# A change to a kernel

A Trainium2 kernel in raw Bass. Each change is traced through the code before it is run; then its result is given, and at the end why.

## The inputs

From the reference program:

~~~python
kernel_name = 'mk_flamingo_gated_d4_seqx_r8_6b99dd'
~~~

The reference program's inputs, by name, type and shape:

~~~text
x: float32 [8, 256, 128]
ctx_1024: float32 [8, 512, 128]
itok_BxS_8_8191: int32 [8, 256]
itok_BxS2_1_8191: int32 [8, 512]
mask_BxSxS2_if1: int32 [8, 256, 512]
mask_SxS2_bk0: bool [256, 512]
mask_BxS2_bk1: bool [8, 512]
g_xattn: float32 [4]
g_ffn: float32 [4]
L0_xattn_Wq: float32 [128, 128]
L0_xattn_bq: float32 [128]
L0_xattn_Wk: float32 [128, 128]
L0_xattn_bk: float32 [128]
L0_xattn_Wv: float32 [128, 128]
L0_xattn_bv: float32 [128]
L0_xattn_Wo: float32 [128, 128]
L0_xattn_bo: float32 [128]
L0_ffn_Wg: float32 [128, 8]
L0_ffn_W1: float32 [8, 128, 512]
L0_ffn_b1: float32 [8, 512]
L0_ffn_W2: float32 [8, 512, 128]
L0_ffn_b2: float32 [8, 128]
L1_xattn_w_query: float32 [128, 16, 64]
L1_xattn_b_query: float32 [16, 1, 64]
L1_xattn_w_value: float32 [128, 16, 64]
L1_xattn_b_value: float32 [16, 1, 64]
L1_xattn_w_key: float32 [128, 16, 64]
L1_xattn_b_key: float32 [16, 1, 64]
L1_xattn_w_projection: float32 [16, 128, 64]
L1_xattn_b_projection: float32 [1, 128]
L1_ffn_rhs: float32 [128, 128]
L2_xattn_W_q: float32 [128, 128]
L2_xattn_W_k: float32 [128, 128]
L2_xattn_W_v: float32 [128, 128]
L2_xattn_W_o: float32 [128, 128]
L2_ffn_router_W: float32 [128, 15]
L2_ffn_router_b: float32 [15]
L2_ffn_sW1: float32 [128, 128]
L2_ffn_sb1: float32 [128]
L2_ffn_sW2: float32 [128, 128]
L2_ffn_sb2: float32 [128]
L2_ffn_eW1: float32 [15, 128, 128]
L2_ffn_eb1: float32 [15, 128]
L2_ffn_eW2: float32 [15, 128, 128]
L2_ffn_eb2: float32 [15, 128]
L3_xattn_Wq: float32 [128, 128]
L3_xattn_bq: float32 [128]
L3_xattn_Wk: float32 [128, 128]
L3_xattn_bk: float32 [128]
L3_xattn_Wv: float32 [128, 128]
L3_xattn_bv: float32 [128]
L3_xattn_Wo: float32 [128, 128]
L3_xattn_bo: float32 [128]
L3_ffn_weight: float32 [128, 128]
L3_ffn_bias: float32 [128]
~~~

## The kernel

This version passes the check below. Parts that the changes do not touch are left out, as marked.

~~~python
from contextlib import ExitStack
import numpy as np
import concourse.bass as bass
from concourse import mybir
P = 128
B, S, S2, D = 8, 256, 512, 128
NTILE = B * S // P
QT = S // P
KT = S2 // P
CHUNK = 512
NCHUNK = B * S // CHUNK
HEADS = 16
BIG = 2.0 ** 100
# ... lines 14 to 16 left out
I32 = mybir.dt.int32
U8 = mybir.dt.uint8
# ... lines 19 to 22 left out
class Phase:
    used = []
    def __init__(self, nc, name):
        self.nc, self.name, self.stack = nc, name, ExitStack()
    def __enter__(self):
        self.stack.__enter__()
        return self
    def __exit__(self, *exc):
        return self.stack.__exit__(*exc)
    def sb(self, name, shape, dt=F32):
        return self.stack.enter_context(self.nc.sbuf_tensor(f"{self.name}_{name}", shape, dt))
    def ps(self, name, shape, dt=F32):
        return self.stack.enter_context(self.nc.psum_tensor(f"{self.name}_{name}", shape, dt))
    def sem(self, name):
        handle = self.nc.alloc_semaphore(f"{self.name}_{name}")
        Phase.used.append(handle)
        return handle
    @staticmethod
    def clear_used(nc):
        nc.clear_and_free_semaphores(Phase.used)
        nc.all_engine_barrier()
        Phase.used.clear()
    def block(self):
        return self.nc.Block(no_gpsimd_drain=True)
class Resident:
    pass
def load_phase(nc, io, res):
    with Phase(nc, "load") as ph:
        loaded, gates_in, gates_done = ph.sem("loaded"), ph.sem("gates_in"), ph.sem("gates_done")
# ... lines 52 to 55 left out
            def _(sp):
                sp.dma_start(raw_gates[:, 0:4], io["g_xattn"].partition_broadcast(P)).then_inc(gates_in, 16)
                sp.dma_start(raw_gates[:, 4:8], io["g_ffn"].partition_broadcast(P)).then_inc(gates_in, 16)
                sp.dma_start(res.ident[:], io["c_ident"]).then_inc(loaded, 16)
                sp.dma_start(res.X[:], io["x"].rearrange("(t p) d -> p t d", p=P)).then_inc(loaded, 16)
                sp.wait_ge(loaded, 32)
            @block.scalar
            def _(act):
                act.wait_ge(gates_in, 32)
                act.activation(res.gates[:], raw_gates[:], ACT.Tanh).then_inc(gates_done, 1)
                act.wait_ge(gates_done, 1)
            @block.vector
            def _(dve):
                dve.memset(res.ones[:], 1.0).then_inc(ones_done, 1)
                dve.memset(res.onesb[:], 1.0).then_inc(ones_done, 1)
                dve.wait_ge(loaded, 32)
                dve.tensor_copy(res.identb[:], res.ident[:]).then_inc(cast_done, 1)
                dve.wait_ge(cast_done, 1)
                dve.wait_ge(ones_done, 2)
def norm_phase(nc, io, res, name, transposed=True):
# ... lines 76 to 113 left out
            def _(act):
                act.wait_ge(var_done, 1)
                act.activation(std[:], var_eps[:], ACT.Sqrt).then_inc(std_done, 1)
                if transposed:
                    for c in range(NCHUNK):
                        act.wait_ge(turned, c + 1)
                        act.copy(res.xnT[:, c * CHUNK:(c + 1) * CHUNK], psT[c % 2][:]).then_inc(copied, 1)
                    act.wait_ge(copied, NCHUNK)
# ... lines 122 to 134 left out
        stored = ph.sem("stored")
        with ph.block() as block:
            @block.sync
            def _(sp):
                sp.dma_start(io["out"].rearrange("(t p) d -> p t d", p=P), res.X[:]).then_inc(stored, 16)
                sp.wait_ge(stored, 16)
# ... lines 141 to 144 left out
    scale = 1.0 / float(np.sqrt(L0_E))
# ... lines 146 to 150 left out
        ctxT = ph.sb("ctxT", [P, NTILE, P, 2])
# ... lines 152 to 157 left out
        wq = ph.sb("wq", [P, D])
        wkv = ph.sb("wkv", [P, 2 * D])
        bq = ph.sb("bq", [P, D])
# ... lines 161 to 163 left out
        w_in, ctx_in = ph.sem("w_in"), [ph.sem(f"ctx_in{i}") for i in range(4)]
        q_ready, kv_ready, q_out, kv_out = ph.sem("q_ready"), ph.sem("kv_ready"), ph.sem("q_out"), ph.sem("kv_out")
        n_w = 7
# ... lines 167 to 195 left out
            def _(dve):
                dve.wait_ge(w_in, 16 * n_w)
                dve.wait_ge(ctx_in[0], 32)
                for t in range(NTILE):
                    dve.wait_ge(q_ready, t + 1)
                    dve.tensor_tensor(Q[:, t, :], psQ[t % 2][:, 0:D], bq[:], ALU.add).then_inc(q_out, 1)
                    dve.wait_ge(kv_ready, t + 1)
                    dve.tensor_tensor(K[:, t], psKV[t % 2][:, :, 0:D], bkv[:, :, 0:D], ALU.add).then_inc(kv_out, 1)
                    dve.tensor_tensor(V[:, t], psKV[t % 2][:, :, D:2 * D], bkv[:, :, D:2 * D], ALU.add).then_inc(kv_out, 1)
# ... lines 205 to 228 left out
        parts = [ph.sb(f"parts{i}", [P, 3, CHUNK], BF16) for i in range(2)]
        psG = [ph.ps(f"psG{i}", [P, 4, D]) for i in range(2)]
        psB = ph.ps("psB", [P, HEADS])
        psR = ph.ps("psR", [1, D])
        psK = [ph.ps(f"psK{i}", [P, CHUNK]) for i in range(2)]
        w_in, folded, fold_copied = ph.sem("w_in"), ph.sem("folded"), ph.sem("fold_copied")
# ... lines 235 to 237 left out
        n_w = 10
# ... lines 239 to 258 left out
                def step(v, b, first=False, last=False):
                    weighted(v - 1, 1 - b)
                    if not last:
                        pool.wait_ge(add_done, v)
                        products(v + 1, 1 - b)
                    subtract(v, b)
# ... lines 265 to 387 left out
def project_out(nc, io, res, ph, O, wo_name, bo_name, gate):
    wo = ph.sb("wo", [P, D])
    bo = ph.sb("bo", [1, D])
    OT = [ph.sb(f"OT{i}", [P, CHUNK]) for i in range(2)]
    psT = [ph.ps(f"psT{i}", [P, CHUNK]) for i in range(2)]
    psY = [ph.ps(f"psY{i}", [P, CHUNK]) for i in range(2)]
    w_in, turned, copied, projected, added = (ph.sem(n) for n in ("w_in", "turned", "copied", "projected", "added"))
    with ph.block() as block:
        @block.sync
        def _(sp):
            sp.dma_start(wo[:], io[wo_name]).then_inc(w_in, 16)
            sp.dma_start(bo[:], io[bo_name].unsqueeze(0)).then_inc(w_in, 16)
# ... lines 400 to 421 left out
        def _(act):
            for c in range(NCHUNK):
                act.wait_ge(turned, c + 1)
                if c >= 2:
                    act.wait_ge(projected, c - 1)
                act.copy(OT[c % 2][:], psT[c % 2][:]).then_inc(copied, 1)
        @block.vector
        def _(dve):
            for c in range(NCHUNK):
                dve.wait_ge(projected, c + 1)
# ... lines 432 to 442 stand in the diff
        b2 = ph.sb("b2", [E, D])
        hT = [ph.sb(f"hT{i}", [P, HC, CHUNK]) for i in range(2)]
        cT = ph.sb("cT", [E, NTILE, P])
        psH = [ph.ps(f"psH{i}", [P, CHUNK]) for i in range(HB)]
        psY = [ph.ps(f"psY{i}", [P, 4, D]) for i in range(2)]
        w_in = [ph.sem(f"w_in{i}") for i in range(2)]
# ... lines 449 to 451 left out
        with ph.block() as block:
            @block.sync
            def _(sp):
                def load(e, b):
                    ds = bass.ds(e, 1)
                    sp.dma_start(w1[b][:], w1_dram[ds].rearrange("o p h -> p (o h)")).then_inc(w_in[b], 16)
                    sp.dma_start(w2[b][:], w2_dram[ds].rearrange("o (c p) d -> p (o c) d", p=P)).then_inc(w_in[b], 16)
                    sp.dma_start(b1[b][:], biases[ds].rearrange("o p c -> p (o c)")).then_inc(w_in[b], 16)
# ... lines 460 to 533 left out
            def _(dve):
# ... lines 535 to 542 left out
                for c in range(NCHUNK):
                    dve.wait_ge(b2_made, c + 1)
# ... lines 545 to 550 stand in the diff
        wg = ph.sb("wg", [P, E])
        bg = ph.sb("bg", [P, E])
        iota = ph.sb("iota", [P, E])
# ... lines 554 to 562 left out
        w_in, logits, biased, topped, shifted, exped, summed, inverted, normed = (
            ph.sem(n) for n in ("w_in", "logits", "biased", "topped", "shifted", "exped", "summed", "inverted", "normed"))
# ... lines 565 to 568 left out
            def _(sp):
                sp.dma_start(wg[:], io[w_name]).then_inc(w_in, 16)
                sp.dma_start(iota[:], io["c_iota"][0:E].partition_broadcast(P)).then_inc(w_in, 16)
                if b_name:
                    sp.dma_start(bg[:], io[b_name].partition_broadcast(P)).then_inc(w_in, 16)
            @block.tensor
            def _(pe):
                pe.wait_ge(w_in, 48 if b_name else 32)
                for t in range(NTILE):
                    last = pe.matmul(psL[:, t, :], res.xnT[:, t * P:(t + 1) * P], wg[:], start=True, stop=True)
                last.then_inc(logits, 1)
            @block.scalar
            def _(act):
                act.wait_ge(shifted, 1)
                act.activation(prob[:], prob[:], ACT.Exp).then_inc(exped, 1)
# ... lines 584 to 616 left out
    E, H, capacity = 8, 512, 256
    wide = [P, NTILE, E]
    with Phase(nc, "f0") as outer:
        combine = outer.sb("combine", [P, E, NTILE])
        def keep_by_capacity(ph, prob, val, onehot):
            tri = ph.sb("tri", [P, P])
# ... lines 623 to 633 left out
                def _(sp):
                    sp.dma_start(tri[:], io["c_tri"]).then_inc(tri_in, 16)
# ... lines 636 to 675 left out
def layer2_experts(nc, io, res):
    E, top_k = 15, 3
    with Phase(nc, "f2") as outer:
        combine = outer.sb("combine", [P, E + 1, NTILE])
        def chosen(ph, prob, val, onehot):
            mask = ph.sb("mask", [P, NTILE, E])
            step = ph.sem("step")
            with ph.block() as block:
                @block.vector
                def _(dve):
                    dve.tensor_copy(combine[:, 0, :], res.gates[:, 6:7].to_broadcast([P, NTILE])).then_inc(step, 1)
                    dve.tensor_tensor(mask[:], onehot[:, 0], onehot[:, 1], ALU.add).then_inc(step, 1)
                    dve.wait_ge(step, 2)
                    dve.tensor_tensor(mask[:], mask[:], onehot[:, 2], ALU.add).then_inc(step, 1)
                    dve.wait_ge(step, 3)
                    dve.scalar_tensor_tensor(combine[:, 1:, :].rearrange("p e t -> p t e"), mask[:], res.gates[:, 6:7], prob[:],
# ... lines 692 to 698 stand in the diff
COMBOS = ((0, 0), (0, 1), (0, 2), (1, 0), (1, 1), (2, 0))
COMBO_ROWS = len(COMBOS) * PAIR_ROWS
RING = 3
V_COLS = 32
SLOT = HEAD_E + 1
QUAD = 4
QUADS = HEADS // QUAD
HALF = HEADS // 2
class LayerTwo:
    name, weights, keys, q_bias = "a2", "L2", 0, False
    scale = 1.0 / float(np.sqrt(HEAD_E))
    gate, sink, slopes = 2, 1.0, True
class LayerThree:
# ... lines 712 to 866 stand in the diff
        max_rest = ph.sb("max_rest", [HALF * QT, P])
        max_parts = [ph.sb(f"max_parts{i}", [HALF * QT, 3, P], BF16) for i in range(2)]
        probs = [ph.sb(f"probs{i}", [P, KT, S]) for i in range(2 * QUAD)]
# ... lines 870 to 873 left out
        junk = [ph.sb(f"junk{i}", [P, S2], BF16) for i in range(2)]
        carrier = [ph.sb(f"carrier{i}", [P, 1]) for i in range(2)]
        if cfg.slopes:
# ... lines 877 to 888 stand in the diff
        max_turned, max_split = ph.sem("max_turned"), ph.sem("max_split")
# ... lines 890 to 893 left out
        back_turned, back_copied, projected, added = (ph.sem(n) for n in ("back_turned", "back_copied", "projected", "added"))
# ... lines 895 to 897 left out
        def steps(eng, step):
# ... lines 899 to 903 left out
            step(B, B % RING, 0)
# ... lines 905 to 940 stand in the diff
                maxima(B - 1, (B - 1) % RING, 1)
# ... lines 942 to 948 stand in the diff
                        pool.tensor_scalar(madd[r][:], mask_i[r][:], 0.0, -BIG, ALU.is_equal, ALU.mult).then_inc(masked, 1)
                        pool.tensor_scalar(maddT[r][:], maskT_i[r][:], 0.0, -BIG, ALU.is_equal, ALU.mult).then_inc(masked, 1)
                    else:
                        pool.tensor_copy(padT_now[r][:], padT[:, bass.ds(u, 1), :].rearrange("p o k -> p (o k)")).then_inc(pad_taken, 1)
                        pool.tensor_tensor(madd[r][:], tri[:], pad[:, bass.ds(u, 1), :].to_broadcast([P, QT, S2]), ALU.mult).then_inc(pad_mixed, 1)
# ... lines 954 to 961 left out
                with pool.Fori(1, 2) as i:
                    for r in range(RING):
                        masks(RING * i + r, r, i, False)
                for u in range(2 * RING, B):
# ... lines 966 to 971 stand in the diff
                        for g in range(2):
                            n = t * 2 + g
                            last = pe.transpose(psX[:, n * P:(n + 1) * P], OT[:, g, t * P:(t + 1) * P], res.ident[:])
# ... lines 975 to 980 left out
                def project(u):
                    pe.wait_ge(back_copied, u + 1)
# ... lines 983 to 988 stand in the diff
                def maximum(v, r, h, t, first):
                    n = QT * h + t
                    if not (first and n < 2):
                        pe.wait_ge(max_read, v * HEADS * QT + n - 1)
# ... lines 993 to 1071 left out
                turn_back(B - 1)
# ... lines 1073 to 1078 stand in the diff
                def copy_back(u):
                    act.wait_ge(back_turned, u + 1)
                    act.copy(AT[:], psX[:, 0:S]).then_inc(back_copied, 1)
# ... lines 1082 to 1102 left out
                steps(act, step)
                read_out(B - 1)
# ... lines 1105 to 1110 stand in the diff
                    dve.tensor_scalar(den[:], turned[:, :, :, HEAD_E:2 * SLOT:SLOT], cfg.sink, None, ALU.add).then_inc(den_done, 1)
# ... lines 1112 to 1118 left out
                def add(u):
# ... lines 1120 to 1129 left out
                def split_max(v, half):
                    done = (2 * v + half) * n_split
                    dve.wait_ge(max_turned, 2 * v + half + 1)
                    m, parts = psX[0:HALF * QT, 0:P], max_parts[half]
                    dve.tensor_scalar(parts[:, 0, :], m, -1.0, None, ALU.mult).then_inc(max_split, 1)
                    dve.wait_ge(max_split, done + 1)
                    dve.scalar_tensor_tensor(max_rest[:], m, -1.0, parts[:, 0, :], ALU.mult, ALU.subtract).then_inc(max_split, 1)
                    dve.wait_ge(max_split, done + 2)
                    dve.tensor_copy(parts[:, 1, :], max_rest[:]).then_inc(max_split, 1)
                    dve.wait_ge(max_split, done + 3)
                    dve.tensor_tensor(parts[:, 2, :], max_rest[:], parts[:, 1, :], ALU.subtract).then_inc(max_split, 1)
# ... lines 1141 to 1147 stand in the diff
                        if take_exp and s == MAX_SLOTS[1]:
# ... lines 1149 to 1164 left out
WIDE_E = 64
WIDE_V = HEADS * WIDE_E
W_PAIRS = HEADS // 2
VC = WIDE_V // CHUNK
def layer1_attention(nc, io, res):
    halves = 2
    with Phase(nc, "a1") as ph:
        max_scr = nc.dram_tensor("a1_max", [RING, HEADS * QT, P], BF16).ap()
        G, q_bias, wv, wo, bias_row = res.G, res.q_bias, res.wv1, res.wo1, res.bias_row1
        cT = [ph.sb(f"cT{i}", [P, S2]) for i in range(RING)]
        cTb = [ph.sb(f"cTb{i}", [P, S2], BF16) for i in range(RING)]
        q_op = [ph.sb(f"q_op{i}", [P, HEADS, S]) for i in range(RING)]
        q_b = [ph.sb(f"q_b{i}", [P, S], BF16) for i in range(4)]
        values = [ph.sb(f"values{i}", [P, KT, WIDE_V]) for i in range(RING)]
# ... lines 1179 to 1186 left out
        psM = [ph.ps(f"psM{i}", [P, S2]) for i in range(2)]
# ... lines 1188 to 1190 left out
        psY = ph.ps("psY", [P, CHUNK])
        loaded = [ph.sem(f"loaded{i}") for i in range(RING)]
        cast, zeroed, q_cast = ph.sem("cast"), ph.sem("zeroed"), ph.sem("q_cast")
# ... lines 1194 to 1201 left out
        projected, added = ph.sem("projected"), ph.sem("added")
# ... lines 1203 to 1212 left out
        with ph.block() as block:
            @block.sync
            def _(sp):
                def load(u, r):
                    sp.dma_start(cT[r][:], io["ctxT"][:, bass.ds(u * S2, S2)]).then_inc(loaded[r], 16)
# ... lines 1218 to 1379 left out
            def _(dve):
# ... lines 1381 to 1389 left out
                def step(v, r, turn, inner=False):
# ... lines 1391 to 1394 left out
                    for s in range(HEADS):
# ... lines 1396 to 1407 left out
                        if take_max and s == MAX_SLOT:
# ... lines 1409 to 1411 left out
                            dve.tensor_scalar(max_b[:], psY[0:HEADS * QT, 0:P], -1.0, None, ALU.mult).then_inc(max_cast, 1)
# ... lines 1413 to 1416 left out
ROUND = 1.5 * 2.0 ** 23
# ... lines 1418 to 1423 stand in the diff
        wq = ph.sb("wq", [P, D], BF16)
# ... lines 1425 to 1432 left out
        psY = [ph.ps(f"psY{i}", [P, 4, D]) for i in range(2)]
        w_in, step, w_turned, w_copied = (ph.sem(n) for n in ("w_in", "step", "w_turned", "w_copied"))
        rounded, turned, copied, made, scaled, added = (ph.sem(n) for n in ("rounded", "turned", "copied", "made", "scaled", "added"))
        with ph.block() as block:
# ... lines 1437 to 1442 stand in the diff
                dve.wait_ge(step, 1)
# ... lines 1444 to 1471 left out
                for c in range(NCHUNK):
                    dve.wait_ge(made, c + 1)
                    for k in range(4):
                        t = 4 * c + k
                        dve.scalar_tensor_tensor(tmp[k % 2][:], psY[c % 2][:, k, :], x_gate[:, t:t + 1], col_scale[:],
# ... lines 1477 to 1482 stand in the diff
                pe.wait_ge(rounded, 1)
                for c in range(NCHUNK):
# ... lines 1485 to 1502 left out
            def _(act):
# ... lines 1504 to 1509 stand in the diff
        w_abs, w_mean, w_low, x_abs, x_scale, x_inv, out_scale = (
# ... lines 1511 to 1513 left out
        wq = ph.sb("wq", [P, D], BF16)
        bias = ph.sb("bias", [P, D])
# ... lines 1516 to 1521 left out
        psY = [ph.ps(f"psY{i}", [P, 4, D]) for i in range(2)]
        w_in, step, x_reduced, x_turned, x_topped, w_reduced, w_summed = (
            ph.sem(n) for n in ("w_in", "step", "x_reduced", "x_turned", "x_topped", "w_reduced", "w_summed"))
# ... lines 1525 to 1528 left out
            def _(sp):
                sp.dma_start(w[:], io["L3_wT"]).then_inc(w_in, 16)
                sp.dma_start(bias[:], io["L3_bias"].partition_broadcast(P)).then_inc(w_in, 16)
# ... lines 1532 to 1590 left out
            def _(act):
                for c in range(NCHUNK):
                    act.wait_ge(turned, c + 1)
                    act.copy(xq[:, c * CHUNK:(c + 1) * CHUNK], psT[c % 2][:]).then_inc(copied, 1)
def more_layouts(a, io):
# ... lines 1596 to 1614 left out
    rest = np.array([ratio ** i for i in range(1, HEADS + 1)], np.float32)
    io["c_slopes"] = np.zeros((9, HEADS, S), np.float32)
    for part in range(3):
        top = (rest.view(np.uint32) & np.uint32(0xFFFF0000)).view(np.float32)
        io["c_slopes"][3 * part:3 * part + 3] = top[None, :, None]
        rest = rest - top
    io["L1_wq"] = a["L1_xattn_w_query"].transpose(1, 2, 0)
    io["L1_wk"] = a["L1_xattn_w_key"].transpose(1, 2, 0)
    io["L1_wv"] = a["L1_xattn_w_value"].reshape(D, WIDE_V)
    io["L1_wo"] = a["L1_xattn_w_projection"].transpose(0, 2, 1).reshape(WIDE_V, D)
# ... lines 1625 to 1631 stand in the diff
        res.xn = ph.sb("xn", [P, NTILE, D])
        res.xnT = ph.sb("xnT", [P, NTILE * P])
        res.gates = ph.sb("gates", [P, 8])
        res.ident = ph.sb("ident", [P, P])
# ... lines 1636 to 1662 stand in the diff
    tr = lambda w: np.ascontiguousarray(w.T)
    io = {
        "x": a["x"].reshape(B * S, D),
        "ctxT": np.ascontiguousarray(a["ctx_1024"].reshape(B * S2, D).T),
        "g_xattn": a["g_xattn"], "g_ffn": a["g_ffn"],
        "c_ident": np.eye(P, dtype=np.float32),
    }
# ... lines 1670 to 1684 left out
    io = {n: nc.dram_tensor(f"in_{n}", v.shape, mybir.dt.from_np(v.dtype), kind="ExternalInput").ap() for n, v in arrays.items()}
# ... lines 1686 to 1689 left out
~~~

## The check

Each version is built for the chip and then run in the instruction-level simulator with its race detector on. The run must end, and the outputs must be finite and agree with the reference within bounds. A version can fail by a data race, a semaphore race, a deadlock, NaN or inf, wrong values, a read of memory that it has not written, or a refusal by the build. The simulator fills memory that was never written with NaN and refuses most reads of bytes that still belong to an earlier tile. The race detector takes semaphore waits and drains, with what follows from them, as order. Queue order serves between TensorE's matmuls and transposes, except in the row-tile case below; on another engine it does not order a compute instruction's write after an earlier compute instruction's read, whatever the distance. It also counts as data races, when nothing orders them, two engines on one PSUM bank and 32-partition quadrant, reads included; two matmuls from different row tiles of one tiling mode into one bank and quadrant; and two Pool instructions in which different Q7 cores both read or both write the same 16 partitions, the cores being counted from each operand's start partition. A wait on an engine's compute instruction covers its earlier compute instructions. Most reads of SBUF or PSUM bytes last written under another tensor's name are refused, padding included.

## Change 1, to the kernel above

~~~diff
--- before.py
+++ after.py
@@ -432,11 +432,12 @@
                 x = res.X[:, 4 * c:4 * c + 4, :].rearrange("p t d -> p (t d)")
                 dve.scalar_tensor_tensor(x, psY[c % 2][:], gate, x, ALU.mult, ALU.add).then_inc(added, 1)
             dve.wait_ge(added, NCHUNK)
-def experts(nc, io, res, name, E, H, act_fn, weights, biases, out_bias, combine, gate_done=None):
+def experts(nc, io, res, name, E, H, act_fn, weights, biases, out_bias, combine, beside=None):
     HC = H // P
     w1_dram, w2_dram = weights
     HB = max(2, HC)
     with Phase(nc, name) as ph:
+        ahead = beside(ph) if beside else None
         w1 = [ph.sb(f"w1_{i}", [P, H]) for i in range(2)]
         w2 = [ph.sb(f"w2_{i}", [P, HC, D]) for i in range(2)]
         b1 = [ph.sb(f"b1_{i}", [P, HC]) for i in range(2)]
@@ -545,6 +546,10 @@
                     x = res.X[:, 4 * c:4 * c + 4, :]
                     dve.tensor_tensor(x, psY[c % 2][:], x, ALU.add).then_inc(b2_added, 1)
                 dve.wait_ge(b2_added, NCHUNK)
+            if ahead:
+                @block.gpsimd
+                def _(pool):
+                    ahead.gpsimd(pool)
 def route(nc, io, res, name, E, top_k, w_name, b_name, finish):
     EP = max(E, 8)
     with Phase(nc, name) as ph:
@@ -692,7 +697,8 @@
                                              ALU.mult, ALU.mult).then_inc(step, 1)
                     dve.wait_ge(step, 4)
         route(nc, io, res, "f2r", E, top_k, "L2_router_W", "L2_router_b", chosen)
-        experts(nc, io, res, "f2e", E + 1, D, ACT.Relu, (io["L2_W1"], io["L2_W2"]), io["L2_b1"], io["L2_b2"], combine)
+        experts(nc, io, res, "f2e", E + 1, D, ACT.Relu, (io["L2_W1"], io["L2_W2"]), io["L2_b1"], io["L2_b2"], combine,
+                beside=lambda ph: MaskConstants(ph, res.narrow, io))
 HEAD_E = D // HEADS
 PAIRS = HEADS // 2
 PAIR_ROWS = 2 * HEAD_E
@@ -712,155 +718,106 @@
     name, weights, keys, q_bias = "a3", "L3", 1, True
     scale = float(D) ** -0.5
     gate, sink, slopes = 3, 0.0, False
-def prepare(nc, io, res, cfg, qs, pos_scr, k_op, q_op, values, consts):
-    wo, wv, bias_row = consts.wo, consts.wv, consts.bias_row
-    with Phase(nc, cfg.name + "p") as ph:
-        wq = ph.sb("wq", [P, D])
-        bq, bv, bqs, bo = ph.sb("bq", [P, 1]), ph.sb("bv", [P, 1]), ph.sb("bqs", [P, 1]), ph.sb("bo", [1, D])
-        y = [ph.sb(f"y{i}", [P, CHUNK]) for i in range(2)]
-        rest = ph.sb("rest", [P, CHUNK])
-        parts = [ph.sb(f"parts{i}", [P, 3, CHUNK], BF16) for i in range(2)]
-        if cfg.slopes:
-            pos = ph.sb("pos", [B, S2], I32)
-            posf, posr = ph.sb("posf", [B, S2]), ph.sb("posr", [B, S2])
-            pos_parts = ph.sb("pos_parts", [B, 3, S2], BF16)
-            slopes, slopes_b = ph.sb("slopes", [9, HEADS, S]), ph.sb("slopes_b", [9, HEADS, S], BF16)
-        else:
-            tri_i, triT_i, padT_i = ph.sb("tri_i", [P, QT, S2], U8), ph.sb("triT_i", [P, KT, S], U8), ph.sb("padT_i", [P, B, KT], U8)
-            pad_i = ph.sb("pad_i", [P, B, S2], U8)
-        psY = [ph.ps(f"psY{i}", [P, CHUNK]) for i in range(2)]
-        psB = ph.ps("psB", [1, D])
-        w_in, const_in, projected, biased = ph.sem("w_in"), ph.sem("const_in"), ph.sem("projected"), ph.sem("biased")
-        split, pos_split, bias_made, bias_scaled = ph.sem("split"), ph.sem("pos_split"), ph.sem("bias_made"), ph.sem("bias_scaled")
-        stored, pos_stored, row_done = [ph.sem(f"stored{i}") for i in range(2)], ph.sem("pos_stored"), ph.sem("row_done")
-        cleared, ones_set, slopes_cut, slopes_in, masks_made, pads_made = (
-            ph.sem(n) for n in ("cleared", "ones_set", "slopes_cut", "slopes_in", "masks_made", "pads_made"))
-        n_w = 3 + 3 * cfg.q_bias
-        n_const = 2 if cfg.slopes else 4
-        w = cfg.weights
-        with ph.block() as block:
-            @block.sync
-            def _(sp):
-                sp.dma_start(wq[:], io[w + "_WqT"]).then_inc(w_in, 16)
-                sp.dma_start(wo[:], io[w + "_WoT"]).then_inc(w_in, 16)
-                sp.dma_start(wv[:], io[w + "_WvT"]).then_inc(w_in, 16)
-                if cfg.q_bias:
-                    for t, b in ((bq, "_bq"), (bv, "_bv")):
-                        sp.dma_start(t[:], io[w + b].unsqueeze(1)).then_inc(w_in, 16)
-                    sp.dma_start(bo[:], io[w + "_bo"].unsqueeze(0)).then_inc(w_in, 16)
-                if cfg.slopes:
-                    sp.dma_start(pos[:], io["key_pos"]).then_inc(const_in, 16)
-                    sp.dma_start(slopes[:], io["c_slopes"]).then_inc(const_in, 16)
-                else:
-                    sp.dma_start(tri_i[:], io["tri"].rearrange("(t p) k -> p t k", p=P)).then_inc(const_in, 16)
-                    sp.dma_start(triT_i[:], io["triT"].rearrange("(t p) q -> p t q", p=P)).then_inc(const_in, 16)
-                    sp.dma_start(padT_i[:], io["padT"]).then_inc(const_in, 16)
-                    sp.dma_start(pad_i[:].rearrange("p b k -> p (b k)"), io["pad"].partition_broadcast(P)).then_inc(const_in, 16)
-                for n in range(NCHUNK):
-                    sp.wait_ge(split, 4 * n + 4)
-                    for b in range(2):
-                        sp.dma_start(qs[2 * n + b].rearrange("c f q -> f c q"), parts[n % 2][:, :, b * S:(b + 1) * S]).then_inc(stored[n % 2], 16)
-                if cfg.slopes:
-                    sp.wait_ge(pos_split, 5)
-                    sp.dma_start(pos_scr, pos_parts[:]).then_inc(pos_stored, 16)
-                    sp.wait_ge(slopes_cut, 1)
-                    sp.wait_ge(cleared, 3 * RING)
-                    for r in range(RING):
-                        sp.dma_start(q_op[r][COMBO_ROWS:COMBO_ROWS + 9], slopes_b[:]).then_inc(slopes_in, 16)
-                    sp.wait_ge(pos_stored, 16)
-                    sp.wait_ge(slopes_in, 16 * RING)
-                for i in range(2):
-                    sp.wait_ge(stored[i], 16 * NCHUNK)
-            @block.tensor
-            def _(pe):
-                pe.wait_ge(w_in, 16 * n_w)
-                for n in range(NCHUNK):
-                    if n >= 2:
-                        pe.wait_ge(biased, n - 1)
-                    pe.matmul(psY[n % 2][:], wq[:], res.xnT[:, n * CHUNK:(n + 1) * CHUNK], start=True, stop=True).then_inc(projected, 1)
-                if cfg.q_bias:
-                    pe.matmul(psB[:], bv[:], wo[:], start=True, stop=True).then_inc(bias_made, 1)
-            @block.scalar
-            def _(act):
-                if cfg.q_bias:
-                    act.wait_ge(bias_scaled, 1)
-                for n in range(NCHUNK):
-                    act.wait_ge(projected, n + 1)
-                    if n >= 2:
-                        act.wait_ge(split, 4 * (n - 1))
-                    act.activation(y[n % 2][:], psY[n % 2][:], ACT.Identity, bias=bqs[:] if cfg.q_bias else 0.0, scale=cfg.scale).then_inc(biased, 1)
-                act.wait_ge(const_in, 16 * n_const)
-                if cfg.slopes:
-                    act.copy(slopes_b[:], slopes[:]).then_inc(slopes_cut, 1)
-                else:
-                    act.copy(consts.pad[:], pad_i[:]).then_inc(pads_made, 1)
-                    act.copy(consts.padT[:], padT_i[:]).then_inc(pads_made, 1)
-                    act.wait_ge(pads_made, 2)
-            @block.vector
-            def _(dve):
-                dve.wait_ge(w_in, 16 * n_w)
-                if cfg.q_bias:
-                    dve.tensor_scalar(bqs[:], bq[:], cfg.scale, None, ALU.mult).then_inc(bias_scaled, 1)
-                for r in range(RING):
-                    dve.memset(q_op[r][:], 0.0).then_inc(cleared, 1)
-                    dve.memset(k_op[r][:], 1.0).then_inc(cleared, 1)
-                    dve.memset(values[r][:], 0.0).then_inc(cleared, 1)
-                for n in range(NCHUNK):
-                    dve.wait_ge(biased, n + 1)
-                    if n >= 2:
-                        dve.wait_ge(stored[n % 2], 32 * (n // 2))
-                    p0, p1, p2 = (parts[n % 2][:, k, :] for k in range(3))
-                    dve.tensor_copy(p0, y[n % 2][:]).then_inc(split, 1)
-                    dve.wait_ge(split, 4 * n + 1)
-                    dve.tensor_tensor(rest[:], y[n % 2][:], p0, ALU.subtract).then_inc(split, 1)
-                    dve.wait_ge(split, 4 * n + 2)
-                    dve.tensor_copy(p1, rest[:]).then_inc(split, 1)
-                    dve.wait_ge(split, 4 * n + 3)
-                    dve.tensor_tensor(p2, rest[:], p1, ALU.subtract).then_inc(split, 1)
-                dve.wait_ge(const_in, 16 * n_const)
-                if cfg.slopes:
-                    p0, p1, p2 = (pos_parts[:, k, :] for k in range(3))
-                    dve.tensor_copy(posf[:], pos[:]).then_inc(pos_split, 1)
-                    dve.wait_ge(pos_split, 1)
-                    dve.tensor_copy(p0, posf[:]).then_inc(pos_split, 1)
-                    dve.wait_ge(pos_split, 2)
-                    dve.tensor_tensor(posr[:], posf[:], p0, ALU.subtract).then_inc(pos_split, 1)
-                    dve.wait_ge(pos_split, 3)
-                    dve.tensor_copy(p1, posr[:]).then_inc(pos_split, 1)
-                    dve.wait_ge(pos_split, 4)
-                    dve.tensor_tensor(p2, posr[:], p1, ALU.subtract).then_inc(pos_split, 1)
-                else:
-                    dve.tensor_scalar(consts.tri[:], tri_i[:], BIG, None, ALU.mult).then_inc(masks_made, 1)
-                    dve.tensor_scalar(consts.triT[:], triT_i[:], BIG, None, ALU.mult).then_inc(masks_made, 1)
-                dve.wait_ge(cleared, 3 * RING)
-                for r in range(RING):
-                    for s in range(2):
-                        heads = values[r][:].rearrange("p k (g s j) m -> p (k g) s j m", g=2, s=2)[:, :, s, :, s * SLOT + HEAD_E]
-                        dve.memset(heads, 1.0).then_inc(ones_set, 1)
-                if cfg.q_bias:
-                    dve.wait_ge(bias_made, 1)
-                    dve.tensor_tensor(bias_row[:], psB[:], bo[:], ALU.add).then_inc(row_done, 1)
-                    dve.wait_ge(row_done, 1)
-                dve.wait_ge(ones_set, 2 * RING)
-                if not cfg.slopes:
-                    dve.wait_ge(masks_made, 2)
+class NarrowBuffers:
+    def __init__(self, nc, ph):
+        self.k_op = [ph.sb(f"k_op{i}", [P, PAIRS, S2], BF16) for i in range(RING)]
+        self.q_op = [ph.sb(f"q_op{i}", [P, HEADS, S], BF16) for i in range(RING)]
+        self.values = [ph.sb(f"values{i}", [P, KT, HEADS, V_COLS]) for i in range(RING)]
+        self.wq, self.wv, self.wo = ([ph.sb(f"{n}{i}", [P, D]) for i in range(2)] for n in ("wq", "wv", "wo"))
+        self.bq, self.bv, self.bo = ph.sb("bq", [P, 1]), ph.sb("bv", [P, 1]), ph.sb("bo", [1, D])
+        self.pos_scr = nc.dram_tensor("pos_parts", [B, 3, S2], BF16).ap()
+    def add_masks(self, ph):
+        self.tri, self.triT = ph.sb("tri", [P, QT, S2], BF16), ph.sb("triT", [P, KT, S], BF16)
+        self.padT, self.pad = ph.sb("padT", [P, B, KT]), ph.sb("pad", [P, B, S2], BF16)
+class NarrowConstants:
+    def __init__(self, ph, nb):
+        self.nb = nb
+        self.slopes, self.slopes_b = ph.sb("slopes", [9, HEADS, S]), ph.sb("slopes_b", [9, HEADS, S], BF16)
+        self.pos = ph.sb("pos", [B, S2], I32)
+        self.posf, self.posr = ph.sb("posf", [B, S2]), ph.sb("posr", [B, S2])
+        self.pos_parts = ph.sb("pos_parts", [B, 3, S2], BF16)
+        self.const_in, self.zeroed, self.filled, self.ones_set = (ph.sem(n) for n in ("const_in", "zeroed", "filled", "ones_set"))
+        self.slopes_cut, self.pos_cut, self.placed, self.weights_in = (ph.sem(n) for n in ("slopes_cut", "pos_cut", "placed", "weights_in"))
+    def sync(self, sp, io):
+        nb = self.nb
+        sp.dma_start(self.pos[:], io["key_pos"]).then_inc(self.const_in, 16)
+        sp.dma_start(self.slopes[:], io["c_slopes"]).then_inc(self.const_in, 16)
+        for i, w in enumerate(("L2", "L3")):
+            for tile, name in ((nb.wq, "_WqT"), (nb.wv, "_WvT"), (nb.wo, "_WoT")):
+                sp.dma_start(tile[i][:], io[w + name]).then_inc(self.weights_in, 16)
+        sp.dma_start(nb.bq[:], io["L3_bq"].unsqueeze(1)).then_inc(self.weights_in, 16)
+        sp.dma_start(nb.bv[:], io["L3_bv"].unsqueeze(1)).then_inc(self.weights_in, 16)
+        sp.dma_start(nb.bo[:], io["L3_bo"].unsqueeze(0)).then_inc(self.weights_in, 16)
+        sp.wait_ge(self.pos_cut, 5)
+        sp.dma_start(nb.pos_scr, self.pos_parts[:]).then_inc(self.placed, 16)
+        sp.wait_ge(self.slopes_cut, 1)
+        sp.wait_ge(self.zeroed, RING)
+        for r in range(RING):
+            sp.dma_start(nb.q_op[r][COMBO_ROWS:COMBO_ROWS + 9], self.slopes_b[:]).then_inc(self.placed, 16)
+        sp.wait_ge(self.placed, 16 * (RING + 1))
+        sp.wait_ge(self.weights_in, 16 * 9)
+    def scalar(self, act):
+        act.wait_ge(self.const_in, 32)
+        act.copy(self.slopes_b[:], self.slopes[:]).then_inc(self.slopes_cut, 1)
+        act.wait_ge(self.slopes_cut, 1)
+    def vector(self, dve):
+        p0, p1, p2 = (self.pos_parts[:, k, :] for k in range(3))
+        cut = self.pos_cut
+        for r in range(RING):
+            dve.memset(self.nb.q_op[r][:], 0.0).then_inc(self.zeroed, 1)
+        dve.wait_ge(self.const_in, 32)
+        dve.tensor_copy(self.posf[:], self.pos[:]).then_inc(cut, 1)
+        dve.wait_ge(cut, 1)
+        dve.tensor_copy(p0, self.posf[:]).then_inc(cut, 1)
+        dve.wait_ge(cut, 2)
+        dve.tensor_tensor(self.posr[:], self.posf[:], p0, ALU.subtract).then_inc(cut, 1)
+        dve.wait_ge(cut, 3)
+        dve.tensor_copy(p1, self.posr[:]).then_inc(cut, 1)
+        dve.wait_ge(cut, 4)
+        dve.tensor_tensor(p2, self.posr[:], p1, ALU.subtract).then_inc(cut, 1)
+    def gpsimd(self, pool):
+        nb = self.nb
+        for r in range(RING):
+            pool.memset(nb.values[r][:], 0.0).then_inc(self.filled, 1)
+            pool.memset(nb.k_op[r][:], 1.0).then_inc(self.filled, 1)
+        pool.wait_ge(self.filled, 2 * RING)
+        for r in range(RING):
+            for s in range(2):
+                heads = nb.values[r][:].rearrange("p k (g s j) m -> p (k g) s j m", g=2, s=2)[:, :, s, :, s * SLOT + HEAD_E]
+                pool.memset(heads, 1.0).then_inc(self.ones_set, 1)
+        pool.wait_ge(self.ones_set, 2 * RING)
+class MaskConstants:
+    def __init__(self, ph, nb, io):
+        self.nb, self.io = nb, io
+        self.tri_i, self.triT_i = ph.sb("tri_i", [P, QT, S2], U8), ph.sb("triT_i", [P, KT, S], U8)
+        self.padT_i, self.pad_i = ph.sb("padT_i", [P, B, KT], U8), ph.sb("pad_i", [P, B, S2], U8)
+        self.mask_in, self.mask_done = ph.sem("mask_in"), ph.sem("mask_done")
+    def gpsimd(self, pool):
+        nb, io = self.nb, self.io
+        pool.dma_start(self.tri_i[:], io["tri"].rearrange("(t p) k -> p t k", p=P)).then_inc(self.mask_in, 16)
+        pool.dma_start(self.triT_i[:], io["triT"].rearrange("(t p) q -> p t q", p=P)).then_inc(self.mask_in, 16)
+        pool.dma_start(self.padT_i[:], io["padT"]).then_inc(self.mask_in, 16)
+        pool.dma_start(self.pad_i[:].rearrange("p b k -> p (b k)"), io["pad"].partition_broadcast(P)).then_inc(self.mask_in, 16)
+        for r in range(RING):
+            pool.memset(nb.k_op[r][COMBO_ROWS:P], 1.0).then_inc(self.mask_done, 1)
+        pool.wait_ge(self.mask_in, 64)
+        pool.tensor_scalar(nb.tri[:], self.tri_i[:], BIG, None, ALU.mult).then_inc(self.mask_done, 1)
+        pool.tensor_scalar(nb.triT[:], self.triT_i[:], BIG, None, ALU.mult).then_inc(self.mask_done, 1)
+        pool.tensor_copy(nb.padT[:], self.padT_i[:]).then_inc(self.mask_done, 1)
+        pool.tensor_copy(nb.pad[:], self.pad_i[:]).then_inc(self.mask_done, 1)
+        pool.wait_ge(self.mask_done, RING + 4)
 def narrow_attention(nc, io, res, cfg):
     rows = COMBO_ROWS + (9 if cfg.slopes else 0)
     with Phase(nc, cfg.name) as ph:
         qs = nc.dram_tensor(cfg.name + "_qs", [B, 3, D, S], BF16).ap()
         ks = res.keys[cfg.keys]
-        pos_scr = nc.dram_tensor(cfg.name + "_pos", [B, 3, S2], BF16).ap()
-        consts = Resident()
-        wo, wv, bias_row = consts.wo, consts.wv, consts.bias_row = ph.sb("wo", [P, D]), ph.sb("wv", [P, D]), ph.sb("bias_row", [1, D])
-        if not cfg.slopes:
-            tri, triT = consts.tri, consts.triT = ph.sb("tri", [P, QT, S2], BF16), ph.sb("triT", [P, KT, S], BF16)
-            padT = consts.padT = ph.sb("padT", [P, B, KT])
-            pad = consts.pad = ph.sb("pad", [P, B, S2], BF16)
-        k_op = [ph.sb(f"k_op{i}", [P, PAIRS, S2], BF16) for i in range(RING)]
-        q_op = [ph.sb(f"q_op{i}", [P, HEADS, S], BF16) for i in range(RING)]
+        nb = res.narrow
+        k_op, q_op, values, wq, wv, wo = nb.k_op, nb.q_op, nb.values, nb.wq[cfg.keys], nb.wv[cfg.keys], nb.wo[cfg.keys]
+        bias_row, bqs = ph.sb("bias_row", [1, D]), ph.sb("bqs", [P, 1])
+        y = [ph.sb(f"y{i}", [P, CHUNK]) for i in range(2)]
+        y_rest = ph.sb("y_rest", [P, CHUNK])
+        y_parts = [ph.sb(f"y_parts{i}", [P, 3, CHUNK], BF16) for i in range(2)]
         cT = [ph.sb(f"cT{i}", [P, S2]) for i in range(RING)]
-        values = [ph.sb(f"values{i}", [P, KT, HEADS, V_COLS]) for i in range(RING)]
-        prepare(nc, io, res, cfg, qs, pos_scr, k_op, q_op, values, consts)
         madd = [ph.sb(f"madd{i}", [P, QT, S2], BF16) for i in range(RING)]
         maddT = [ph.sb(f"maddT{i}", [P, KT, S], BF16) for i in range(RING)]
         mx = [ph.sb(f"mx{i}", [P, HEADS * QT]) for i in range(RING)]
@@ -877,12 +834,16 @@
             mask_i = [ph.sb(f"mask{i}", [P, QT, S2], I32) for i in range(RING)]
             maskT_i = [ph.sb(f"maskT{i}", [P, KT, S], I32) for i in range(RING)]
         else:
+            tri, triT, padT, pad = nb.tri, nb.triT, nb.padT, nb.pad
             padT_now = [ph.sb(f"padT_now{i}", [P, KT]) for i in range(RING)]
         psM = [ph.ps(f"psM{i}", [P, S2]) for i in range(2)]
         psE = [ph.ps(f"psE{i}", [P, KT, S]) for i in range(2)]
         psO = ph.ps("psO", [P, 2, S])
         psX = ph.ps("psX", [P, CHUNK])
-        n_loads = 2 * len(COMBOS) + len(COMBOS) + 1 + (3 + 2 if cfg.slopes else 0)
+        n_loads = 3 * len(COMBOS) + 1 + 3 * cfg.slopes
+        biased, split, stored = ph.sem("biased"), ph.sem("split"), [ph.sem(f"stored{i}") for i in range(2)]
+        query_made, bias_scaled, bias_made, row_done = (ph.sem(n) for n in ("query_made", "bias_scaled", "bias_made", "row_done"))
+        mask_in = [ph.sem(f"mask_in{i}") for i in range(RING)]
         loaded = [ph.sem(f"loaded{i}") for i in range(RING)]
         masked = ph.sem("masked")
         max_scored, max_read = ph.sem("max_scored"), ph.sem("max_read")
@@ -905,36 +866,58 @@
         with ph.block() as block:
             @block.sync
             def _(sp):
-                def load(u, r):
+                def load_masks(u, r):
+                    if cfg.slopes:
+                        one = bass.ds(u, 1)
+                        sp.dma_start(mask_i[r][:], io["mask"][one].rearrange("o (t p) k -> p (o t) k", p=P)).then_inc(mask_in[r], 16)
+                        sp.dma_start(maskT_i[r][:], io["maskT"][one].rearrange("o (t p) q -> p (o t) q", p=P)).then_inc(mask_in[r], 16)
+                def load_keys(u, r):
                     one = bass.ds(u, 1)
                     for c, (cq, ck) in enumerate(COMBOS):
                         rows_c = slice(c * PAIR_ROWS, (c + 1) * PAIR_ROWS)
                         sp.dma_start(k_op[r][rows_c], ks[one, ck].rearrange("o (t r) k -> (o r) t k", r=PAIR_ROWS)).then_inc(loaded[r], 16)
+                    if cfg.slopes:
+                        for a in range(3):
+                            at = COMBO_ROWS + 3 * a
+                            sp.dma_start(k_op[r][at:at + 3], nb.pos_scr[one].rearrange("o c k -> (o c) k").unsqueeze(1).to_broadcast([3, PAIRS, S2])).then_inc(loaded[r], 16)
+                    sp.dma_start(cT[r][:], io["ctxT"][:, bass.ds(u * S2, S2)]).then_inc(loaded[r], 16)
+                def load_queries(u, r):
+                    one = bass.ds(u, 1)
+                    for c, (cq, ck) in enumerate(COMBOS):
                         for j in range(2):
                             rows_j = slice(c * PAIR_ROWS + j * HEAD_E, c * PAIR_ROWS + (j + 1) * HEAD_E)
                             sp.dma_start(q_op[r][rows_j, j::2, :],
                                          qs[one, cq].rearrange("o (t j e) q -> j (o e) t q", j=2, e=HEAD_E)[j]).then_inc(loaded[r], 16)
-                    sp.dma_start(cT[r][:], io["ctxT"][:, bass.ds(u * S2, S2)]).then_inc(loaded[r], 16)
-                    if cfg.slopes:
-                        for a in range(3):
-                            at = COMBO_ROWS + 3 * a
-                            sp.dma_start(k_op[r][at:at + 3], pos_scr[one].rearrange("o c k -> (o c) k").unsqueeze(1).to_broadcast([3, PAIRS, S2])).then_inc(loaded[r], 16)
-                        sp.dma_start(mask_i[r][:], io["mask"][one].rearrange("o (t p) k -> p (o t) k", p=P)).then_inc(loaded[r], 16)
-                        sp.dma_start(maskT_i[r][:], io["maskT"][one].rearrange("o (t p) q -> p (o t) q", p=P)).then_inc(loaded[r], 16)
+                def store_queries(n):
+                    sp.wait_ge(split, 4 * n + 4)
+                    for b in range(2):
+                        sp.dma_start(qs[2 * n + b].rearrange("c f q -> f c q"), y_parts[n % 2][:, :, b * S:(b + 1) * S]).then_inc(stored[n % 2], 16)
                 def maxima(v, r, half):
                     sp.wait_ge(max_split, (2 * v + half + 1) * n_split)
                     for c in range(3):
                         sp.dma_start(q_op[r][rows + c:rows + c + 1, half * HALF:(half + 1) * HALF, :].rearrange("o h (t q) -> o (h t) q", q=P),
                                      max_parts[half][:, c, :]).then_inc(max_in[half], 16)
-                load(0, 0)
-                load(1, 1)
+                load_masks(0, 0)
+                load_keys(0, 0)
+                store_queries(0)
+                sp.wait_ge(stored[0], 32)
+                load_queries(0, 0)
+                load_masks(1, 1)
+                load_keys(1, 1)
+                load_queries(1, 1)
+                for n in range(1, NCHUNK):
+                    store_queries(n)
+                for i in range(2):
+                    sp.wait_ge(stored[i], 16 * NCHUNK)
                 maxima(0, 0, 0)
                 maxima(0, 0, 1)
                 with sp.Fori(0, (B - 2) // RING) as i:
                     for k in range(RING):
                         v, r = RING * i + 2 + k, (2 + k) % RING
                         sp.wait_ge(exped, (v - 2) * HEADS + 1)
-                        load(v, r)
+                        load_masks(v, r)
+                        load_keys(v, r)
+                        load_queries(v, r)
                         maxima(v - 1, (r - 1) % RING, 0)
                         maxima(v - 1, (r - 1) % RING, 1)
                 maxima(B - 1, (B - 1) % RING, 0)
@@ -942,7 +925,8 @@
             @block.gpsimd
             def _(pool):
                 def masks(u, r, turn, first):
-                    pool.wait_ge(loaded[r], 16 * n_loads * (turn + 1))
+                    if cfg.slopes:
+                        pool.wait_ge(mask_in[r], 32 * (turn + 1))
                     if not first:
                         pool.wait_ge(exped, (u - RING + 1) * HEADS)
                     if cfg.slopes:
@@ -966,6 +950,13 @@
                     masks(u, u % RING, u // RING, False)
             @block.tensor
             def _(pe):
+                for n in range(NCHUNK):
+                    if n >= 2:
+                        pe.wait_ge(biased, n - 1)
+                    pe.matmul(psM[n % 2][:], wq[:], res.xnT[:, n * CHUNK:(n + 1) * CHUNK], start=True, stop=True).then_inc(query_made, 1)
+                if cfg.q_bias:
+                    pe.matmul(psX[0:1, 0:D], nb.bv[:], wo[:], start=True, stop=True).then_inc(bias_made, 1)
+                pe.wait_ge(biased, NCHUNK)
                 def turn_out(u):
                     pe.wait_ge(out_read, u + 1)
                     for t in range(QT):
@@ -983,6 +974,8 @@
                     for t in range(QT):
                         y = psX[:, t * P:(t + 1) * P]
                         if cfg.q_bias:
+                            if t == 0:
+                                pe.wait_ge(row_done, 1)
                             pe.matmul(y, res.ones[0:1, :], bias_row[:], start=True, stop=False)
                         last = pe.matmul(y, AT[:, t * P:(t + 1) * P], wo[:], start=not cfg.q_bias, stop=True)
                     last.then_inc(projected, 1)
@@ -1073,6 +1066,13 @@
                 project(B - 1)
             @block.scalar
             def _(act):
+                if cfg.q_bias:
+                    act.wait_ge(bias_scaled, 1)
+                for n in range(NCHUNK):
+                    act.wait_ge(query_made, n + 1)
+                    if n >= 2:
+                        act.wait_ge(split, 4 * (n - 1))
+                    act.activation(y[n % 2][:], psM[n % 2][:], ACT.Identity, bias=bqs[:] if cfg.q_bias else 0.0, scale=cfg.scale).then_inc(biased, 1)
                 def read_out(u):
                     act.wait_ge(weighted, (u + 1) * QUADS)
                     act.copy(OT[:], psO[:]).then_inc(out_read, 1)
@@ -1105,6 +1105,23 @@
                 copy_back(B - 1)
             @block.vector
             def _(dve):
+                if cfg.q_bias:
+                    dve.tensor_scalar(bqs[:], nb.bq[:], cfg.scale, None, ALU.mult).then_inc(bias_scaled, 1)
+                for n in range(NCHUNK):
+                    dve.wait_ge(biased, n + 1)
+                    if n >= 2:
+                        dve.wait_ge(stored[n % 2], 32 * (n // 2))
+                    p0, p1, p2 = (y_parts[n % 2][:, k, :] for k in range(3))
+                    dve.tensor_copy(p0, y[n % 2][:]).then_inc(split, 1)
+                    dve.wait_ge(split, 4 * n + 1)
+                    dve.tensor_tensor(y_rest[:], y[n % 2][:], p0, ALU.subtract).then_inc(split, 1)
+                    dve.wait_ge(split, 4 * n + 2)
+                    dve.tensor_copy(p1, y_rest[:]).then_inc(split, 1)
+                    dve.wait_ge(split, 4 * n + 3)
+                    dve.tensor_tensor(p2, y_rest[:], p1, ALU.subtract).then_inc(split, 1)
+                if cfg.q_bias:
+                    dve.wait_ge(bias_made, 1)
+                    dve.tensor_tensor(bias_row[:], psX[0:1, 0:D], nb.bo[:], ALU.add).then_inc(row_done, 1)
                 def normalise(u):
                     dve.wait_ge(out_turned, u + 1)
                     turned = psX[:].rearrange("p (n j m) -> p n j m", n=4, j=4)
@@ -1141,7 +1158,7 @@
                 def step(v, r, turn, inner=False):
                     take_max, take_exp, finish = inner or v < B, inner or v >= 1, inner or v >= 2
                     if take_max:
-                        dve.wait_ge(masked, 2 * v + 2)
+                        dve.wait_ge(masked, 2 * v + 1)
                     for s in range(HEADS):
                         if take_max:
                             maximum(v, r, s)
@@ -1418,6 +1435,7 @@
 INT8_MAX = 127.0
 def layer1_int8(nc, io, res):
     with Phase(nc, "q1") as ph:
+        ahead = NarrowConstants(ph, res.narrow)
         wT = ph.sb("wT", [P, D])
         w_max, w_scale, w_inv = (ph.sb(n, [P, 1]) for n in ("w_max", "w_scale", "w_inv"))
         wr = ph.sb("wr", [P, D])
@@ -1437,6 +1455,10 @@
             @block.sync
             def _(sp):
                 sp.dma_start(wT[:], io["L1_rhsT"]).then_inc(w_in, 16)
+                ahead.sync(sp, io)
+            @block.gpsimd
+            def _(pool):
+                ahead.gpsimd(pool)
             @block.vector
             def _(dve):
                 dve.tensor_reduce(x_max[:], res.xn[:], AX.X, ALU.max, apply_absolute_value=True).then_inc(step, 1)
@@ -1477,6 +1499,7 @@
                                                  ALU.mult, ALU.mult).then_inc(scaled, 1)
                         dve.wait_ge(scaled, t + 1)
                         dve.tensor_tensor(res.X[:, t, :], res.X[:, t, :], tmp[k % 2][:], ALU.add).then_inc(added, 1)
+                ahead.vector(dve)
                 dve.wait_ge(added, NTILE)
             @block.tensor
             def _(pe):
@@ -1504,6 +1527,7 @@
                 for c in range(NCHUNK):
                     act.wait_ge(turned, c + 1)
                     act.copy(xq[:, c * CHUNK:(c + 1) * CHUNK], psT[c % 2][:]).then_inc(copied, 1)
+                ahead.scalar(act)
 def layer3_ternary(nc, io, res):
     with Phase(nc, "q3") as ph:
         w = ph.sb("w", [P, D])
@@ -1625,7 +1649,7 @@
     io["L1_bq"] = a["L1_xattn_b_query"].reshape(HEADS, WIDE_E).T
     io["L1_bv"] = a["L1_xattn_b_value"].reshape(W_PAIRS, P).T
     io["L1_bp"] = a["L1_xattn_b_projection"]
-def build(nc, io, stop=99, start=0):
+def build(nc, io):
     res = Resident()
     with Phase(nc, "res") as ph:
         res.X = ph.sb("X", [P, NTILE, D])
@@ -1636,27 +1660,37 @@
         res.identb = ph.sb("identb", [P, P], BF16)
         res.ones = ph.sb("ones", [P, P])
         res.onesb = ph.sb("onesb", [P, P], BF16)
-        res.G = ph.sb("G", [P, HEADS, D])
-        res.q_bias = ph.sb("q_bias", [P, HEADS])
-        res.wv1 = ph.sb("wv1", [P, WIDE_V])
-        res.wo1 = ph.sb("wo1", [P, W_PAIRS, D])
-        res.bias_row1 = ph.sb("bias_row1", [1, D])
-        res.keys = [nc.dram_tensor(f"keys{i}", [B, 3, D, S2], BF16).ap() for i in (2, 3)]
         load_phase(nc, io, res)
-        steps = [
-            lambda: (norm_phase(nc, io, res, "n0"), layer0_attention(nc, io, res)),
-            lambda: (norm_phase(nc, io, res, "n1"), layer0_experts(nc, io, res)),
-            lambda: (norm_phase(nc, io, res, "n2"), layer1_attention(nc, io, res)),
-            lambda: (norm_phase(nc, io, res, "n3", transposed=False), layer1_int8(nc, io, res)),
-            lambda: (norm_phase(nc, io, res, "n4"), narrow_attention(nc, io, res, LayerTwo)),
-            lambda: (norm_phase(nc, io, res, "n5"), layer2_experts(nc, io, res)),
-            lambda: (norm_phase(nc, io, res, "n6"), narrow_attention(nc, io, res, LayerThree)),
-            lambda: (norm_phase(nc, io, res, "n7", transposed=False), layer3_ternary(nc, io, res)),
-        ]
-        for n, step in enumerate(steps[start:stop]):
-            if n in (3, 5, 7):
-                Phase.clear_used(nc)
-            step()
+        with Phase(nc, "ahead") as pa:
+            res.G = pa.sb("G", [P, HEADS, D])
+            res.q_bias = pa.sb("q_bias", [P, HEADS])
+            res.wv1 = pa.sb("wv1", [P, WIDE_V])
+            res.wo1 = pa.sb("wo1", [P, W_PAIRS, D])
+            res.bias_row1 = pa.sb("bias_row1", [1, D])
+            res.keys = [nc.dram_tensor(f"keys{i}", [B, 3, D, S2], BF16).ap() for i in (2, 3)]
+            norm_phase(nc, io, res, "n0")
+            layer0_attention(nc, io, res)
+            norm_phase(nc, io, res, "n1")
+            layer0_experts(nc, io, res)
+            norm_phase(nc, io, res, "n2")
+            layer1_attention(nc, io, res)
+        Phase.clear_used(nc)
+        with Phase(nc, "narrow") as pn:
+            res.narrow = NarrowBuffers(nc, pn)
+            norm_phase(nc, io, res, "n3", transposed=False)
+            layer1_int8(nc, io, res)
+            norm_phase(nc, io, res, "n4")
+            narrow_attention(nc, io, res, LayerTwo)
+            Phase.clear_used(nc)
+            with Phase(nc, "masks") as pm:
+                res.narrow.add_masks(pm)
+                norm_phase(nc, io, res, "n5")
+                layer2_experts(nc, io, res)
+                norm_phase(nc, io, res, "n6")
+                narrow_attention(nc, io, res, LayerThree)
+        Phase.clear_used(nc)
+        norm_phase(nc, io, res, "n7", transposed=False)
+        layer3_ternary(nc, io, res)
         store_phase(nc, io, res)
 def layouts(inputs):
     a = {k: np.asarray(v) for k, v in inputs.items()}
~~~

### Trace

1. Hunks in order.
- `experts` gains `beside`; `MaskConstants` is built in phase f2e and runs on a new Pool block.
- `layer2_experts` passes `beside`.
- `prepare` is removed. `NarrowBuffers` holds `k_op`, `q_op`, `values`, weights and masks. `NarrowConstants` fills them in q1. `MaskConstants` fills the masks and resets `k_op[r][COMBO_ROWS:P]`.
- `narrow_attention` gains `y`, `y_rest`, `y_parts`, `bqs`; `n_loads` changes; new semaphores include `mask_in[r]`, `stored`, `split`, `biased`, `row_done`.
- SP: `load` is split in three and `store_queries` is added.
- Pool `masks`: waits on `mask_in[r]` for slopes only, no longer on `loaded[r]`.
- PE: query matmuls into `psM`, bias matmul into `psX[0:1, 0:D]`, `row_done` wait.
- ACT and DVE: the query split moves in.
- DVE `step`: `wait_ge(masked, 2 * v + 2)` becomes `2 * v + 1`.
- `layer1_int8` hosts `NarrowConstants`.
- `build`: nested phases and moved clears.

2. `n_loads`. Slopes: `load_keys` gives 6 + 3 + 1 = 10 DMAs, `load_queries` gives 12, total 22; the formula gives 18 + 1 + 3 = 22. Without slopes: 7 + 12 = 19 = 18 + 1. The counts match.

3. `mask_in[r]`. Two DMAs of 16 per load; the wait is 32(turn+1), the full count. u=0: 32; u=3: 64; u=7, r=1, turn 2: 96. The reload for v=3 follows `sp.wait_ge(exped, 17)`. The exponentials of batch 1 depend on later work than Pool's `masks(0)`, which had passed its wait at 32, so a later increment cannot meet an earlier wait. The exponential's waits are left out.

4. Query chain. PE n=2 waits `biased >= 1` before rewriting `psM[0]`, which ACT n=0 has read. ACT n=2 waits `split >= 4`, the last read of `y[0]`; n=3 waits 8. DVE n=2 waits `stored[0] >= 32`, n=3 waits `stored[1] >= 32`. `y_rest` rewritten at n+1: the write follows `wait_ge(split, 4n+1)` with the new n, which covers the earlier p2. SP stores chunk 0 (batches 0, 1), waits `stored[0] >= 32`, loads queries 0 and 1. The second pair on `stored[0]` needs `split >= 12`, issued after that wait. Final counts: 4 DMAs each, 64 = 16·NCHUNK. No cycle: DVE n=3 needs store 1, which needs only `split >= 8`.

5. PSUM handover. `pe.wait_ge(biased, NCHUNK)` precedes the first score matmul into `psM`. `psX` for LayerThree: DVE reads `psX[0:1, 0:D]` after `bias_made`. The next PE write to `psX` is the transpose of the maxima, which needs DVE's maxima, issued after the `bias_row` add; a wait on a later DVE instruction covers it. The transpose's lines are left out. `project` waits `row_done >= 1` before reading `bias_row`. Banks: `psM` 2, `psE` is 4·256·4 = 4096 bytes, 2 banks each, `psO` 1, `psX` 1, total 8; no PSUM tensor is added.

6. Contents that now persist between layers. COMBO_ROWS = 6·16 = 96. LayerTwo has rows = 105: slopes in `q_op` rows 96–104, maxima in 105–107, positions in `k_op` 96–104. LayerThree has rows = 96: maxima overwrite `q_op` rows 96–98, and `MaskConstants` resets `k_op[96:128]` to 1.0. Stale slope rows 99–104 matter only if a matmul contracts beyond rows+3; the matmul lines are left out. Is a stale row 96–98 read in the maximum pass? In the passing code the ring reuse at v=3 already held old maxima there, so a maximum pass over those rows would have been wrong from v=3 on; it must stop at `rows`. The zero pattern of rows 0–95 stays, since `j::2` loads hit the same positions. The ones columns in `values` survived ring reuse before for the same reason.

7. `NarrowConstants`. The slopes DMA waits `slopes_cut >= 1` and `zeroed >= 3`; `pos_scr` waits `pos_cut >= 5`; SP ends on `placed >= 64` and `weights_in >= 144` (9 DMAs). Pool memsets write whole 128-partition operands from partition 0, and the ones memsets follow `filled >= 6`. `zeroed` comes after DVE's main loop, which needs nothing from later SP work. All tensors are written under their own names before phase a2.

8. `MaskConstants`. The three memsets start at partition 96 in three different tensors; earlier writers of `k_op` lie in earlier blocks. The `tensor_scalar` and copies follow `mask_in >= 64` and all start at partition 0. End wait 7 = 3 + 4. Whether the builder accepts uint8 inputs on Pool, the Trainium skill does not say.

9. Space. Persistent narrow buffers per partition: `k_op` 3·8 KiB, `q_op` 3·8 KiB, `values` 3·8 KiB, weights 3 KiB: 75 KiB, the bias tiles and the masks left out. In a2 the new growth is `y` 4, `y_rest` 2, `y_parts` 6 KiB and weights, against 18.5 KiB freed with phase "ahead". The total cannot be formed, since several allocations are left out.

10. The `masked` wait. With slopes, Pool writes `madd[r]` then `maddT[r]`, each `.then_inc(masked, 1)`. For batch v, `madd` brings the count to 2v+1 and `maddT` to 2v+2. v=0: wait 1, `madd[0]` done, `maddT[0]` not covered. v=7: wait 15, `madd[1]` done. After the wait `maximum(v, r, s)` runs; its scores `psM` are [P, S2] per query tile, the layout of `madd` [P, QT, S2]. So the maximum pass fits `madd`, and 2v+1 is an exact count for it. All increments come from Pool in one order, so no semaphore race arises.

11. Who covers `maddT[r]`? It has the layout of `psE` [P, KT, S], used in the exponential pass for batch v−1 in step v. For v ≤ 7 a DVE wait at 2v+1 covers `maddT(v−1)` at count 2v. For step B, `take_max` is false; the last DVE wait is 15, while `maddT(7)` needs 16. Unless the reader waits on `masked` itself, `maddT[1]` of batch 7 is unordered. A PE reader is also exposed: the exponential pass of batch v is ordered through `max_in`, `max_split` and DVE's wait at 2v+1, which leaves out `maddT(v)` unless a later wait intervenes. The reading lines are left out.

12. Non-slopes branch. Printed: `padT_now` increments `pad_taken`, `madd` gets `tri·pad` with `pad_mixed`. The lines that increment `masked` are left out, so whether 2v+1 marks the finished `madd` is not shown. `pad_mixed` suggests `madd` is finished by a following instruction. Removing the `loaded` wait is harmless: its inputs `tri`, `pad`, `padT` come from f2e, and reuse waits `exped`.

13. Weighing. Every added chain closes on a printed line. The one loosened wait leaves `maddT` of batch 7 without a printed cover, but no printed line reads `maddT` without a wait, and 2v+1 is exact for `madd`. A data race there is possible, not shown; a build refusal for space or Pool operands ranks second. The riskiest new accesses that are printed are the reload of `qs`, closed by `sp.wait_ge(stored[0], 32)`, and the reuse of `psM`, closed by `pe.wait_ge(biased, NCHUNK)`. The forecast is a pass, with moderate confidence.

Verdict before the run: it passes the check (chance of passing: 52 in 100).

### Result

The version failed with a data race.

~~~text
RaceCondition: Serialization hazard (Pool instruction with Q7 core 0 writing SBUF partitions 96-111 then Pool instruction with Q7 core 6 writing SBUF partitions 96-111): the earlier instruction is Pool instruction #348 and engine Pool is only synchronized with Pool instructions through #341 when the current instruction issues; two Q7 cores both reading, or both writing, the same 16 SBUF partitions at the same time can corrupt data and hang the Pool engine (seen on trn2 hardware). Make the Pool engine wait for the earlier instruction's completion before it issues the current one.
Earlier instruction:
I-12797 :  PL Memset out=[dt.bfloat16@narrow_k_op2_set+393216:[[4096, 32], [1, 4096]]] mode=Const constant=16256  update:S[f2e_mask_done]++1
Current instruction:
I-12799 :  PL TensorScalarPtr wait:S[f2e_mask_in]>=64 out=[dt.bfloat16@masks_tri_set:[[1024, 128], [1, 1024]]] in=[dt.uint8@f2e_tri_i_set:[[1024, 128], [1, 1024]], 1267650600228229400000000000000] op0=AluOpType.mult reverse0=False op1=AluOpType.bypass reverse1=False apply_transpose=False is_tensor_scalar_addr=False is_scalar_tensor_tensor=False is_tensor_tensor_scan=False negate_second_output=False  update:S[f2e_mask_done]++1
~~~

## Trying a fix

The message sets the last `k_op` memset in `MaskConstants.gpsimd`, Pool instruction #348, against the `tensor_scalar` into `nb.tri`. `COMBO_ROWS` is 6·16 = 96, so `k_op[r][COMBO_ROWS:P]` covers 32 partitions and its operand starts at 96: Q7 core 0 writes partitions 96-111. The `tensor_scalar` starts at partition 0, so core 6 writes 96-111. The tensors differ, but the partitions are shared. Its only printed wait, `mask_in` at 64, covers four DMAs and no memset; Pool is synchronized with itself only through #341. The added memsets set this off. Step 8 saw both start partitions but drew no conflict. A repair needs Pool to wait for all RING memsets before the first full-height operation; beside the `mask_in` wait, the DMAs stay in flight meanwhile. `NarrowConstants` and the printed `masks` operations start at partition 0.

~~~diff
--- before.py
+++ after.py
@@ -802,4 +802,5 @@
             pool.memset(nb.k_op[r][COMBO_ROWS:P], 1.0).then_inc(self.mask_done, 1)
         pool.wait_ge(self.mask_in, 64)
+        pool.wait_ge(self.mask_done, RING)
         pool.tensor_scalar(nb.tri[:], self.tri_i[:], BIG, None, ALU.mult).then_inc(self.mask_done, 1)
         pool.tensor_scalar(nb.triT[:], self.triT_i[:], BIG, None, ALU.mult).then_inc(self.mask_done, 1)
~~~

Only the three memsets can raise `mask_done` before the new wait, so 3 means that all have completed, and the later four increments follow it up to the existing end wait of 7. No other engine is printed on that semaphore, so no cycle arises and no space is added. The remaining risk is LayerThree, which runs after f2e: its left-out `masked` increments may not fit `2 * v + 1`. A pass is the likelier result. Chance of passing: 80 in 100.

The patched version passed the check.

The pass, on a patched version that was not run on a chip, confirms that the wait cures the fault: it orders what the message names, and the DMAs stay in flight beside the memsets. Given up is the overlap of one core's products with other cores' memsets. Untried: memsets of whole `k_op[r]` from partition 0 would put the same cores on the same partitions, and `load_keys` rewrites rows 0–95. So the added wait is one repair, not one that every repair "needs".

## Why change 1 failed

The deciding rule comes from the check's terms: two Pool instructions in which different cores write the same 16 partitions need a wait or an explicit drain between them, even on different tensors. The removed `prepare` ran the `k_op` memsets, over whole tiles, and the `tri` and `triT` products on DVE, where the rule has no part. The message says this can corrupt data and hang Pool on trn2; the Trainium skill, GPSIMD Engine Reference, agrees that consecutive Pool instructions are no barrier between cores.

The trace in hindsight. Step 8 noted that the memsets' tensors differ, and never compared a memset with the products after it. The check's terms speak of partitions, not tensors. Mapping each start partition to its core, then noting that `mask_in` is raised only by DMAs and that `mask_done` is first awaited at `RING + 4`, would have shown the race. Step 13's "Every added chain closes on a printed line" is therefore false, and it ranked `maddT`, whose readers are left out, above a fault that was fully printed. Nor is the `masked` wait "The one loosened wait": steps 1 and 12 record that Pool's wait on `loaded[r]` was removed as well. The patched version keeps `2 * v + 1` and passed, so that suspicion did not fail the check. The counts of steps 2, 3 and 5 recount correctly. In step 4 the counts hold, but `split >= 4` is not "the last read of `y[0]`": that read is `split` 2, which the wait covers. Step 9's "18.5 KiB freed" is false: `G` 8, `wv1` 4, `wo1` 4 and `bias_row1` 0.5 KiB with 64 bytes of `q_bias` make about 16.6 KiB. Neither slip bears on the race.

To carry over. When work moves onto the Pool queue, compare the start partitions of Pool instructions that no wait separates, neighbours or not, across tensors too. Where they differ and the partition ranges overlap, and both write or both read there, look for a drain, or for a wait on the semaphore of the earlier instruction or of a later compute instruction on Pool, made directly or through work that itself waited for it; a wait on DMAs that did not themselves wait for it does not serve.
